# Re-timing the self-attention pipeline: value projection, layer norm, tile turns and context splits moved to other slots

A Trainium2 kernel in raw Bass, reviewed for correctness before it was run.

## The reference

~~~python
import numpy as np
import jax
import jax.numpy as jnp
def _softmax(x, axis=-1):
    return jax.nn.softmax(x, axis=axis)
def _gelu(x):
    return jax.nn.gelu(x, approximate=True)
def _silu(x):
    return jax.nn.silu(x)
def _sigmoid(x):
    return jax.nn.sigmoid(x)
def _layernorm(x, axis=-1, eps=1e-05):
    m = jnp.mean(x, axis=axis, keepdims=True)
    v = jnp.var(x, axis=axis, keepdims=True)
    return (x - m) / jnp.sqrt(v + eps)
def _scatter_add(tgt, idx, src, axis=0):
    return tgt.at[idx].add(src)
def _segment_sum(src, seg, n):
    return jax.ops.segment_sum(src, seg, n)
kernel_name = 'mk_decoder_postln_d1_seqx_r4_5496be'
def setup_inputs(seed: int=0):
    np.random.seed(seed)
    _w = jnp.asarray
    def _rec_inputs():
        import jax
        import jax.numpy as jnp
        _rk = jax.random.key(seed)
        x = -0.0003929 + 0.9999 * jax.random.normal(jax.random.fold_in(_rk, 1), (8, 112, 512), jnp.float32)
        _lenS = 112 - jax.random.randint(jax.random.fold_in(_rk, 7), (8,), 0, max(1, 112 // 4) + 1, jnp.int32)
        _lenS2 = 375 - jax.random.randint(jax.random.fold_in(_rk, 8), (8,), 0, max(1, 375 // 4) + 1, jnp.int32)
        _ctx_1024P = jax.random.normal(jax.random.fold_in(_rk, 11), (8, 16, 256), jnp.float32)
        _ctx_1024c = jax.random.dirichlet(jax.random.fold_in(_rk, 511), 0.3 * jnp.ones((16,), jnp.float32), (8, 375))
        _ctx_1024t = jnp.einsum('bsk,bkd->bsd', _ctx_1024c, _ctx_1024P)
        _ctx_1024t = _ctx_1024t * jax.lax.rsqrt(jnp.mean(jnp.square(_ctx_1024t)) + 1e-12) * 0.953939
        ctx_1024 = 0.000227908 + 0.99994 * (_ctx_1024t + 0.3 * jax.random.normal(jax.random.fold_in(_rk, 611), (8, 375, 256), jnp.float32))
        return (x, ctx_1024)
    x, ctx_1024 = _rec_inputs()
    def _L0_attn_setup():
        import jax, jax.numpy as jnp
        import numpy as np
        DIM = 512
        N_HEADS = 16
        HEAD_DIM = DIM // N_HEADS
        WINDOW = 64
        B, S = (2, 512)
        key = jax.random.key(seed)
        kx, kq, kk, kv, ko = jax.random.split(key, 5)
        bound = 1.0 / np.sqrt(DIM)
        x = jax.random.normal(kx, (B, S, DIM), dtype=jnp.float32)
        wq = jax.random.uniform(kq, (DIM, DIM), jnp.float32, -bound, bound)
        wk = jax.random.uniform(kk, (DIM, DIM), jnp.float32, -bound, bound)
        wv = jax.random.uniform(kv, (DIM, DIM), jnp.float32, -bound, bound)
        wo = jax.random.uniform(ko, (DIM, DIM), jnp.float32, -bound, bound)
        return {'x': x, 'wq': wq, 'wk': wk, 'wv': wv, 'wo': wo}
    _L0_attn_all = _L0_attn_setup()
    _L0_attn_in = {k: v for k, v in _L0_attn_all.items() if k in ('wq', 'wk', 'wv', 'wo')}
    del _L0_attn_all
    def _L0_xattn_setup():
        import jax, jax.numpy as jnp
        import numpy as np
        EPS = 1e-05
        def rmsnorm(x, g, eps=EPS):
            var = jnp.mean(jnp.square(x), axis=-1, keepdims=True)
            return x * jax.lax.rsqrt(var + eps) * g
        key = jax.random.key(seed)
        ks = jax.random.split(key, 8)
        B, Sq, Skv = (2, 1024, 128)
        dim, cdim, H, D = (512, 256, 16, 128)
        inner = H * D
        s = lambda f: 1.0 / np.sqrt(f)
        return {'hidden_states': jax.random.normal(ks[0], (B, Sq, dim), jnp.float32), 'encoder_hidden_states': jax.random.normal(ks[1], (B, Skv, cdim), jnp.float32), 'Wq': jax.random.normal(ks[2], (dim, inner), jnp.float32) * s(dim), 'Wk': jax.random.normal(ks[3], (cdim, inner), jnp.float32) * s(cdim), 'Wv': jax.random.normal(ks[4], (cdim, inner), jnp.float32) * s(cdim), 'Wo': jax.random.normal(ks[5], (inner, dim), jnp.float32) * s(inner), 'gq': jnp.ones((D,), jnp.float32), 'gk': jnp.ones((D,), jnp.float32)}
    _L0_xattn_all = _L0_xattn_setup()
    _L0_xattn_in = {k: v for k, v in _L0_xattn_all.items() if k in ('Wq', 'Wk', 'Wv', 'Wo', 'gq', 'gk')}
    del _L0_xattn_all
    def _L0_ffn_setup():
        import jax, jax.numpy as jnp
        import numpy as np
        TOPK = 2
        N_EXPERTS = 8
        ROUTE_SCALE = 1.0
        key = jax.random.key(seed)
        ks = jax.random.split(key, 7)
        B, T, C = (4, 512, 512)
        H = 352
        HS = 704
        E = N_EXPERTS
        s = 0.02
        return {'x': jax.random.normal(ks[0], (B, T, C), jnp.float32), 'gate_w': jax.random.normal(ks[1], (E, C), jnp.float32) * s, 'gate_bias': jnp.zeros((E,), jnp.float32), 'shared_gw': jax.random.normal(ks[2], (2 * HS, C), jnp.float32) * s, 'shared_dw': jax.random.normal(ks[3], (C, HS), jnp.float32) * s, 'up_w': jax.random.normal(ks[4], (E, 2 * H, C), jnp.float32) * s, 'down_w': jax.random.normal(ks[5], (E, C, H), jnp.float32) * s}
    _L0_ffn_all = _L0_ffn_setup()
    _L0_ffn_in = {k: v for k, v in _L0_ffn_all.items() if k in ('gate_w', 'gate_bias', 'shared_gw', 'shared_dw', 'up_w', 'down_w')}
    del _L0_ffn_all
    return {'x': x, 'ctx_1024': ctx_1024, 'L0_attn_wq': _L0_attn_in['wq'], 'L0_attn_wk': _L0_attn_in['wk'], 'L0_attn_wv': _L0_attn_in['wv'], 'L0_attn_wo': _L0_attn_in['wo'], 'L0_xattn_Wq': _L0_xattn_in['Wq'], 'L0_xattn_Wk': _L0_xattn_in['Wk'], 'L0_xattn_Wv': _L0_xattn_in['Wv'], 'L0_xattn_Wo': _L0_xattn_in['Wo'], 'L0_xattn_gq': _L0_xattn_in['gq'], 'L0_xattn_gk': _L0_xattn_in['gk'], 'L0_ffn_gate_w': _L0_ffn_in['gate_w'], 'L0_ffn_gate_bias': _L0_ffn_in['gate_bias'], 'L0_ffn_shared_gw': _L0_ffn_in['shared_gw'], 'L0_ffn_shared_dw': _L0_ffn_in['shared_dw'], 'L0_ffn_up_w': _L0_ffn_in['up_w'], 'L0_ffn_down_w': _L0_ffn_in['down_w']}
def reference(x, ctx_1024, L0_attn_wq, L0_attn_wk, L0_attn_wv, L0_attn_wo, L0_xattn_Wq, L0_xattn_Wk, L0_xattn_Wv, L0_xattn_Wo, L0_xattn_gq, L0_xattn_gk, L0_ffn_gate_w, L0_ffn_gate_bias, L0_ffn_shared_gw, L0_ffn_shared_dw, L0_ffn_up_w, L0_ffn_down_w):
    import jax
    import jax.numpy as jnp
    def _L0_attn_ref(x, wq, wk, wv, wo):
        import jax, jax.numpy as jnp
        import numpy as np
        DIM = 512
        N_HEADS = 16
        HEAD_DIM = DIM // N_HEADS
        WINDOW = 64
        B, S = (2, 512)
        b, s, d = x.shape
        scale = HEAD_DIM ** (-0.5)
        q = (x @ wq.T).reshape(b, s, N_HEADS, HEAD_DIM)
        k = (x @ wk.T).reshape(b, s, N_HEADS, HEAD_DIM)
        v = (x @ wv.T).reshape(b, s, N_HEADS, HEAD_DIM)
        scores = jnp.einsum('bihd,bjhd->bhij', q, k) * scale
        idx = jnp.arange(s)
        mask = idx[None, :] - idx[:, None] > WINDOW // 2
        scores = jnp.where(mask[None, None, :, :], -jnp.inf, scores)
        attn = jax.nn.softmax(scores, axis=-1)
        out = jnp.einsum('bhij,bjhd->bihd', attn, v).reshape(b, s, d)
        return out @ wo.T
    def _L0_xattn_ref(hidden_states, encoder_hidden_states, Wq, Wk, Wv, Wo, gq, gk):
        import jax, jax.numpy as jnp
        import numpy as np
        EPS = 1e-05
        def rmsnorm(x, g, eps=EPS):
            var = jnp.mean(jnp.square(x), axis=-1, keepdims=True)
            return x * jax.lax.rsqrt(var + eps) * g
        B, Sq, _ = hidden_states.shape
        Skv = encoder_hidden_states.shape[1]
        D = gq.shape[0]
        H = Wq.shape[1] // D
        scale = 1.0 / np.sqrt(D)
        q = (hidden_states @ Wq).reshape(B, Sq, H, D)
        k = (encoder_hidden_states @ Wk).reshape(B, Skv, H, D)
        v = (encoder_hidden_states @ Wv).reshape(B, Skv, H, D)
        q = rmsnorm(q, gq)
        k = rmsnorm(k, gk)
        scores = jnp.einsum('bqhd,bkhd->bhqk', q, k) * scale
        attn = jax.nn.softmax(scores, axis=-1)
        out = jnp.einsum('bhqk,bkhd->bqhd', attn, v)
        out = out.reshape(B, Sq, H * D)
        return out @ Wo
    def _L0_ffn_ref(x, gate_w, gate_bias, shared_gw, shared_dw, up_w, down_w):
        import jax, jax.numpy as jnp
        import numpy as np
        TOPK = 2
        N_EXPERTS = 8
        ROUTE_SCALE = 1.0
        B, T, C = x.shape
        xf = x.reshape(-1, C)
        yg = xf @ shared_gw.T
        y, g = jnp.split(yg, 2, axis=-1)
        shared = jax.nn.silu(g) * y @ shared_dw.T
        scores = jax.nn.sigmoid(xf @ gate_w.T)
        _, topk_idx = jax.lax.top_k(scores + gate_bias, TOPK)
        w = jnp.take_along_axis(scores, topk_idx, axis=-1)
        w = w / jnp.sum(w, axis=-1, keepdims=True) * ROUTE_SCALE
        out = jnp.zeros_like(xf)
        for e in range(N_EXPERTS):
            we = jnp.sum(jnp.where(topk_idx == e, w, 0.0), axis=-1)
            gu = xf @ up_w[e].T
            g_e, u_e = jnp.split(gu, 2, axis=-1)
            h = jax.nn.silu(g_e) * u_e
            out = out + h @ down_w[e].T * we[:, None]
        return (shared + out).reshape(B, T, C)
    x = _layernorm(x + _L0_attn_ref(x, L0_attn_wq, L0_attn_wk, L0_attn_wv, L0_attn_wo), axis=-1)
    x = _layernorm(x + _L0_xattn_ref(x, ctx_1024, L0_xattn_Wq, L0_xattn_Wk, L0_xattn_Wv, L0_xattn_Wo, L0_xattn_gq, L0_xattn_gk), axis=-1)
    x = _layernorm(x + _L0_ffn_ref(x, L0_ffn_gate_w, L0_ffn_gate_bias, L0_ffn_shared_gw, L0_ffn_shared_dw, L0_ffn_up_w, L0_ffn_down_w), axis=-1)
    return x
_drawn_inputs = setup_inputs
def setup_inputs(seed=0):
    import zlib
    import numpy as np
    out = dict(_drawn_inputs(seed))
    spreads = {'L0_xattn_gq': (1.0, 0.2), 'L0_xattn_gk': (1.0, 0.2), 'L0_ffn_gate_bias': (0.0, 0.318)}
    factors = {'L0_attn_wq': 3.611, 'L0_attn_wk': 3.188}
    for name, (base, spread) in spreads.items():
        noise = np.random.default_rng([zlib.crc32(name.encode()), seed]).standard_normal(out[name].shape)
        drawn = base * np.exp(spread * noise) if base else spread * noise
        out[name] = jnp.asarray(drawn.astype(out[name].dtype))
    for name, factor in factors.items():
        out[name] = (out[name] * factor).astype(out[name].dtype)
    return out
~~~

## The kernel before

This version passed the check below.

Parts that the change does not touch are left out, as marked.

~~~python
from contextlib import ExitStack
import concourse.bass as bass
from concourse import mybir
F32 = mybir.dt.float32
F32R = mybir.dt.float32r
U32 = mybir.dt.uint32
ALU = mybir.AluOpType
ACT = mybir.ActivationFunctionType
AX_X = mybir.AxisListType.X
P = 128
BANK = 512
B, T, D = 8, 112, 512
TOK = B * T
DC = D // P
HALF = B // 2
HT = HALF * T
LN_EPS = 1e-5
RMS_EPS = 1e-5
MASKED = -1.0e30
SA_HEADS, SA_DH, WINDOW = 16, 32, 64
QUAD = P // SA_DH
QUADS = SA_HEADS // QUAD
SA_SCALE = float(SA_DH) ** -0.5
XA_HEADS, XA_DH = 16, 128
KV, CD = 375, 256
CC = CD // P
KT_N = 3
KT = KV // KT_N
KVP = KV + 1
PAIRS = XA_HEADS // 2
PW = 2 * XA_DH
XA_SCALE = float(XA_DH) ** -0.5
EXPERTS, HID, SHARED = 8, 352, 704
UNITS_E = EXPERTS + SHARED // HID
HID_TILES = [(0, P), (P, P), (2 * P, HID - 2 * P)]
HC = len(HID_TILES)
UPS = 2 * HC
TILES = TOK // P
UNIT_W = DC * 2 * HID + HC * D
CHUNK = 2 * HID
SLOT_TILES = 2 * TOK // P + EXPERTS - 1
HPAD = HC * P
def hold(eng, sem, i, per, n):
    if isinstance(i, int) and i * per + n <= 0:
        return
    eng.wait_ge(sem, i * per + n)
# ... lines 47 to 64 left out
def layer_norm_stages(env, sem, x, rows, tiles, groups=1):
# ... lines 66 to 71 left out
    def power(pool, g):
        start, end = ([0] + ends)[g], ends[g]
        part = rstd[0:rows, start:end]
        pool.wait_ge(sem["ln_mean"], end)
        pool.tensor_scalar(part, mv[0:rows, start:end, 1], LN_EPS, None, ALU.add).then_inc(sem["ln_eps"], 1)
        pool.wait_ge(sem["ln_eps"], g + 1)
        pool.tensor_tensor(part, part, half[0:rows, start:end], ALU.pow).then_inc(sem["ln_pow"], 1)
    def apply(dve, t):
        dve.wait_ge(sem["ln_pow"], 1 + sum(t >= end for end in ends))
# ... lines 81 to 102 left out
LN_SEMS = ["ln_stat", "ln_mean", "ln_eps", "ln_pow", "ln_done"]
TURN_SEMS = ["turned", "turn_hi", "turn_lo"]
XA_FIRST_SEMS = """q_ready q_hi_done q_sq_done q_lo_done k_ready k_sq_done kss_done kms_done kinv_done khat_done nat_raw_0_loaded
    wq_loaded wk_loaded gains_loaded gain_ready wq_hi_done wq_lo_done wk_hi_done wk_lo_done""".split()
EX_FIRST_SEMS = """up_0_loaded down_0_loaded up_hi_done up_lo_v up_lo_g down_hi_done down_lo_done""".split()
LAND_CTX = 2 * CC * B * KV
LAND_XA = LAND_CTX + 2 * 512 + 3 * 1024 + 512
def land_views(nc):
    def views(user, wanted):
        with ExitStack() as es:
            return {n: es.enter_context(nc.sbuf_tensor(f"{user}_{n}", [P] + shape, dt))[:] for n, shape, dt in wanted}
# ... lines 114 to 122 left out
FRONT = 2 * 2 * TOK + 2 * HT + 2 * KT_N * PW
def front_views(nc):
    wanted = [("qT_hi", [2, TOK], F32R), ("qT_lo", [2, TOK], F32R), ("q_sq", [2, HT], F32), ("k_sq", [KT_N * PW], F32),
              ("k_hat", [KT_N * PW], F32), ("kT_place", [2 * 2 * KVP], F32), ("nat_raw", [2, KT_N * CD], F32)]
    with ExitStack() as es:
        return {n: es.enter_context(nc.sbuf_tensor("front_" + n, [P] + shape, dt))[:] for n, shape, dt in wanted}
def expert_views(nc):
    F, E, NB = F32, EXPERTS, SLOT_TILES
# ... lines 131 to 143 left out
    for raw, dt in (("raw", F32), ("low", F32R)):
        with ExitStack() as es:
            for n, shape, kind in front + [(raw, [2, UNIT_W], dt)] + blocks:
                part = es.enter_context(nc.sbuf_tensor(f"ex_{raw}_{n}", [P] + shape, kind))[:]
                v.setdefault(n, part)
            for n, shape in (("gu_ps", [2, 2, BANK]), ("et_ps", [2, BANK]), ("ey_ps", [2, BANK])):
                v.setdefault(n, es.enter_context(nc.psum_tensor(f"ex_{raw}_{n}", [P] + shape, F32))[:])
    v["logitsT"] = v["logitsT"][0:E]
    return v
def self_attention(nc, env, xT, x, ctxT, wvT, w_quads, w_pairs, ctx_nat, gains):
    N = QUADS * B
    LOWEST = -3.0e38
    resid, xT_hi, xT_lo, ident = env["resid"], env["xT_hi"], env["xT_lo"], env["ident"]
    ctx, wv_hi, wv_lo = env["ctx"], env["wv_hi"], env["wv_lo"]
    SPAN = HALF + 1
    with ExitStack() as es:
        def sb(name, shape, dt=F32):
            return es.enter_context(nc.sbuf_tensor("sa_" + name, shape, dt))
        def ps(name, shape):
            return es.enter_context(nc.psum_tensor("sa_" + name, shape, F32))
        qT, kT = sb("qT", [P, QUADS, TOK]), sb("kT", [P, QUADS, TOK])
        mask = sb("mask", [P, QUAD, T])
        masked = sb("masked", [P, 2, QUAD, T])
        V = sb("V", [P, 3, D])
# ... lines 168 to 171 left out
        probsT = sb("probsT", [P, 2, QUAD * T])
        oT_hi, oT_lo = sb("oT_hi", [P, QUADS, SPAN * T], F32R), sb("oT_lo", [P, QUADS, SPAN * T], F32R)
        row_max = sb("row_max", [P, 2, QUAD])
        row_sum, inv_sum = sb("row_sum", [P, 2, QUAD]), sb("inv_sum", [P, 2, QUAD])
# ... lines 176 to 182 left out
            sum_ready exp_done inv_ready probs_done probsT_ready probsT_copied o_ready oT_hi_done oT_lo_done y_ready
            y_added""".split() + LN_SEMS + TURN_SEMS
        names += [f"{w}_{what}" for w in ("wq", "wk") for what in ("0_loaded", "1_loaded", "hi_done", "lo_done")]
        names += [f"{array}_{c}_loaded" for array in ("wv", "xT") for c in range(DC)]
        sem = {n: es.enter_context(nc.semaphore("sa_" + n)) for n in names}
        first = env["xa_first"]
        st, mv, rstd, half = env["ln_stats"], env["ln_mv"], env["ln_rstd"], env["neg_half"]
        turn, turn_high, turn_low = turn_stages(nc, env, sem, sem["ln_done"], [proj_ps])
        block = es.enter_context(nc.Block())
        k_view = scores_ps[0:KT, 1:1 + KT_N, 0:PW]
        q_view = [scores_ps[:, 0, 0:HT], probsT_ps[:, 0:HT]]
        qT_hi, qT_lo, q_sq, k_sq, k_hat = (env[n] for n in "qT_hi qT_lo q_sq k_sq k_hat".split())
        ctx_raw = xT_raw[:].rearrange("p c t -> p (c t)")[:, 0:CC * HALF * KV].rearrange("p (c t) -> p c t", c=CC)
        wo_raw = wv_raw
        WHICH = {"wq": 0, "wk": 1}
        PROJ = [(0, 0, 0), (0, 0, 1), (0, 1, 0), (0, 1, 1), (1, 0, 0), (1, 0, 1), (1, 1, 0), (2, 0, 0), (2, 0, 1), (1, 1, 1),
                (2, 1, 0), (2, 1, 1), (3, 0, 0), (3, 0, 1), (3, 1, 0), (3, 1, 1)]
        PROJ_SLOTS = {0: (4, 7), 1: (7, 10), 2: (10, 15), 3: (15, 16)}
        ctx_slots = {8: 0, 10: 1, 12: 2, 14: 3, 28: 4, 30: 5}
        wo_slots = {3: 0, 4: 1, 5: 2, 6: 3}
        def wait(eng, name, n):
            if n > 0:
                eng.wait_ge(sem[name], n)
        def proj_done(q, g):
            return max(PROJ.index((q, g, 0)), PROJ.index((q, g, 1))) + 1
        def all_proj(q):
            return max(n for n, (quad, _, _) in enumerate(PROJ) if quad == q) + 1
        def proj_bank(n):
            return (proj_ps, y_ps)[n % 2]
        def copies_in(s):
            first, last = PROJ_SLOTS.get(s - 1, (0, 0))
            late = [last - 1] if last > first else []
            first, last = PROJ_SLOTS.get(s, (0, 0))
            return late, list(range(first, last - 1))
        def wo_part(buf, q):
            return buf[:, q // 2, q % 2, :]
        def places(buf, q, b):
            view = buf[:, q, :].rearrange("p (r t) -> p r t", t=T)
            if b == HALF:
                return view[:, 0:SPAN:HALF, :]
            at = b % HALF
            return view[:, at:at + 1, :]
        def o_copies(u):
            n = 2 if u // QUADS == HALF else 1
            return o_ps[:, 0:T].unsqueeze(1).broadcast_to([P, n, T])
        def tile_cols(t):
            at = t * P - (HALF * T if t >= HALF else 0)
            return slice(at, at + P)
        def ends_tile(u):
            b, q = divmod(u, QUADS)
            return b - 1 if q == QUADS - 1 and 1 <= b < B else None
        def values_in(s):
            if s == QUADS:
                return 1, range(DC)
            if QUADS < s <= QUADS + 2:
                return 2, (2 * (s - QUADS) - 2, 2 * (s - QUADS) - 1)
            b, part = divmod(s + QUADS, QUADS)
            return (b, ((0,), (1, 2), (3,))[part]) if 3 <= b < B and part < 3 else None
        def ctx_part(k):
            half, b = divmod(k, HALF)
            return ctx_raw[:, :, b * KV:(b + 1) * KV], half
        @block.sync
        def _(sp):
            def load_w(w, q):
                wait(sp, w + "_lo_done", q - 1)
                sp.dma_start(w_raw[:, q % 2, WHICH[w], :], w_quads[q, :, WHICH[w], :]).then_inc(sem[f"{w}_{q % 2}_loaded"], 16)
            load_w("wq", 0)
            load_w("wk", 0)
            for c in range(DC):
                sp.dma_start(xT_raw[:, c, :], xT[:, c, :]).then_inc(sem[f"xT_{c}_loaded"], 16)
            for c in range(DC):
                sp.dma_start(wv_raw[:, c, :], wvT[:, c, :]).then_inc(sem[f"wv_{c}_loaded"], 16)
            load_w("wq", 1)
            load_w("wk", 1)
            load_w("wq", 2)
# ... lines 258 to 264 left out
            sp.dma_start(ctx_raw, ctxT[:, :, 0:HALF * KV]).then_inc(sem["ctx_loaded"], 16)
            sp.wait_ge(sem["wo_lo_done"], QUADS)
            sp.dma_start(env["wk_raw"].rearrange("p a n -> p (a n)"), w_pairs[0, :, 4 * PW:6 * PW]).then_inc(first["wk_loaded"], 16)
            sp.dma_start(env["wq_raw"].rearrange("p a n -> p (a n)"), w_pairs[0, :, 0:4 * PW]).then_inc(first["wq_loaded"], 16)
# ... lines 269 to 274 left out
        def _(pool):
# ... lines 276 to 286 left out
            def power(t):
                part = rstd[:, t:t + 1]
                wait(pool, "ln_mean", t + 1)
                pool.tensor_scalar(part, mv[:, t:t + 1, 1], LN_EPS, None, ALU.add).then_inc(sem["ln_eps"], 1)
                wait(pool, "ln_eps", t + 1)
                pool.tensor_tensor(part, part, half[:, t:t + 1], ALU.pow).then_inc(sem["ln_pow"], 1)
            def scaled(u):
                wait(pool, "inv_ready", u + 1)
                pool.tensor_tensor(probs[0:T, u % 3], probs[0:T, u % 3],
                                   inv_sum[0:T, u % 2, :].unsqueeze(2).broadcast_to([T, QUAD, T]),
                                   ALU.mult).then_inc(sem["probs_done"], 1)
            def weights_low(w):
                pool.wait_ge(first[w + "_hi_done"], 1)
                pool.tensor_tensor(env[w + "_lo"], env[w + "_raw"], env[w + "_hi"].bitcast(F32),
                                   ALU.subtract).then_inc(first[w + "_lo_done"], 1)
            for s in range(N):
                u = s - 2
                if u >= 0:
                    scaled(u)
                t = ends_tile(s - 7)
                if t is not None:
                    power(t)
                u = s
                wait(pool, "max_ready", QUAD * (u + 1))
                pool.tensor_tensor(masked[0:T, u % 2], masked[0:T, u % 2],
                                   row_max[0:T, u % 2, :].unsqueeze(2).broadcast_to([T, QUAD, T]),
                                   ALU.subtract).then_inc(sem["shifted_done"], 1)
                if s == 19:
                    weights_low("wk")
                if s == 23:
                    weights_low("wq")
                if s == 25:
                    pool.wait_ge(first["gains_loaded"], 16)
                    pool.tensor_scalar(env["gain"][:], env["gain_in"][:, 0:1], env["gain_in"][:, 1:2], XA_SCALE * XA_DH, ALU.mult,
                                       ALU.mult).then_inc(first["gain_ready"], 1)
            scaled(N - 2)
            scaled(N - 1)
            power(TILES - 2)
# ... lines 325 to 332 left out
            for k in (6, 7):
                part, _ = ctx_part(k)
                wait(pool, "ctx_hi_done", k + 1)
                pool.tensor_tensor(ctx[:, k, CC:2 * CC, :], part, ctx[:, k, 0:CC, :].bitcast(F32),
                                   ALU.subtract).then_inc(sem["ctx_lo_done"], 1)
        @block.scalar
        def _(act):
# ... lines 340 to 349 left out
            def copy_values(b):
                wait(act, "v_ready", b + 1)
                wait(act, "o_ready", QUADS * (b - 2))
                act.copy(V[0:T, b % 3, :], proj_ps[0:T, :]).then_inc(sem["v_copied"], 1)
            split_hi("wq", 0)
# ... lines 355 to 374 left out
            def outputs_high(u):
                b, q = divmod(u, QUADS)
                wait(act, "o_ready", u + 1)
                if b >= HALF:
                    wait(act, "y_ready", QUADS * (b - 3) + q - 3)
                act.copy(places(oT_hi, q, b), o_copies(u)).then_inc(sem["oT_hi_done"], 1)
            def copy_probsT(u):
# ... lines 382 to 384 left out
            def context_high(k):
                part, g = ctx_part(k)
                wait(act, "ctx_loaded", 16 * (g + 1))
                if g == 1:
                    wait(act, "v_ready", B)
                act.copy(ctx[:, k, 0:CC, :], part).then_inc(sem["ctx_hi_done"], 1)
            def queries_out(h):
                act.wait_ge(first["q_ready"], h + 1)
                act.activation(qT_hi[:, h, 0:HT], q_view[h], ACT.Copy, scale=env["gain"][:, 0:1]).then_inc(first["q_hi_done"], 1)
                act.activation(q_sq[:, h, :], q_view[h], ACT.Square).then_inc(first["q_sq_done"], 1)
            for s in range(N):
                late, early = copies_in(s)
                for n in late:
                    copy_projection(n)
                if s == 2:
                    split_hi("wq", 3)
                    split_hi("wk", 3)
                if s >= 1:
                    exponentials(s - 1)
                if s >= 3:
                    outputs_high(s - 3)
                if s >= 2:
                    copy_probsT(s - 2)
                for n in early:
                    copy_projection(n)
                t = ends_tile(s - 8)
                if t is not None:
                    wait(act, "v_ready", min(t + 2, B))
                    turn_high(act, t)
                made = values_in(s)
                if made is not None and made[1][-1] == DC - 1:
                    copy_values(made[0])
                if s in ctx_slots:
                    context_high(ctx_slots[s])
                if s in (17, 21):
                    w = "wk" if s == 17 else "wq"
                    act.wait_ge(first[w + "_loaded"], 16)
                    act.copy(env[w + "_hi"], env[w + "_raw"]).then_inc(first[w + "_hi_done"], 1)
                if s in wo_slots:
                    q = wo_slots[s]
                    wait(act, "wo_loaded", 16)
                    wait(act, "proj_ready", all_proj(2 + q // 2))
                    act.copy(wo_part(qk_hi, q), wo_raw[:, q, :]).then_inc(sem["wo_hi_done"], 1)
            exponentials(N - 1)
# ... lines 429 to 443 left out
        def _(dve):
# ... lines 445 to 464 left out
            split_lo("wk", 2)
            def add_output(t):
                if t == 0:
                    wait(dve, "x_loaded", 16)
                wait(dve, "y_ready", QUADS * (t + 1))
                dve.tensor_tensor(resid[:, t, :], resid[:, t, :], y_ps[:], ALU.add).then_inc(sem["y_added"], 1)
            def outputs_low(u):
                b, q = divmod(u, QUADS)
                wait(dve, "oT_hi_done", u + 1)
                dve.tensor_tensor(places(oT_lo, q, b), o_copies(u), places(oT_hi, q, b).bitcast(F32),
                                  ALU.subtract).then_inc(sem["oT_lo_done"], 1)
            def sums(u):
# ... lines 477 to 480 left out
                dve.reciprocal(inv_sum[0:T, u % 2, :], row_sum[0:T, u % 2, :]).then_inc(sem["inv_ready"], 1)
            def means(t):
                wait(dve, "y_added", t + 1)
                dve.bn_stats(st[:, t, :], resid[:, t, :]).then_inc(sem["ln_stat"], 1)
# ... lines 485 to 490 left out
            def context_low(k):
                part, _ = ctx_part(k)
                wait(dve, "ctx_hi_done", k + 1)
                dve.tensor_tensor(ctx[:, k, CC:2 * CC, :], part, ctx[:, k, 0:CC, :].bitcast(F32),
                                  ALU.subtract).then_inc(sem["ctx_lo_done"], 1)
            def queries_low(h):
                dve.wait_ge(first["q_sq_done"], h + 1)
                dve.scalar_tensor_tensor(out=qT_lo[:, h, 0:HT], in0=q_view[h], scalar=env["gain"][:, 0:1],
                                         in1=qT_hi[:, h, 0:HT].bitcast(F32), op0=ALU.mult,
                                         op1=ALU.subtract).then_inc(first["q_lo_done"], 1)
            for s in range(N):
                u = s
                wait(dve, "scores_ready", u + 1)
                wait(dve, "exp_done", u - 1)
                wait(dve, "shifted_done", u - 1)
                for r in range(QUAD):
                    dve.tensor_tensor_reduce(out=masked[0:T, u % 2, r, :], in0=scores_ps[0:T, r, 0:T], in1=mask[0:T, r, :], scale=1.0,
                                             scalar=LOWEST, op0=ALU.add, op1=ALU.max,
                                             accum_out=row_max[0:T, u % 2, r:r + 1]).then_inc(sem["max_ready"], 1)
                t = ends_tile(s - 5)
                if t is not None:
                    add_output(t)
                if s == 2:
                    split_lo("wq", 3)
                    split_lo("wk", 3)
                if s >= 3:
                    outputs_low(s - 3)
                if s >= 1:
                    sums(s - 1)
                t = ends_tile(s - 6)
                if t is not None:
                    means(t)
                t = ends_tile(s - 7)
                if t is not None:
                    normalise(t)
                if s in wo_slots:
                    q = wo_slots[s]
                    wait(dve, "wo_hi_done", q + 1)
                    dve.tensor_tensor(wo_part(qk_lo, q), wo_raw[:, q, :], wo_part(qk_hi, q).bitcast(F32),
                                      ALU.subtract).then_inc(sem["wo_lo_done"], 1)
                t = ends_tile(s - 8)
                if t is not None:
                    turn_low(dve, t)
                if s - 1 in ctx_slots:
                    context_low(ctx_slots[s - 1])
            add_output(TILES - 2)
            sums(N - 1)
            outputs_low(N - 3)
            outputs_low(N - 2)
            means(TILES - 2)
            dve.wait_ge(first["k_sq_done"], 2)
            dve.tensor_reduce(env["k_ss"][0:KT, :], k_sq[0:KT, :].rearrange("p (a d) -> p a d", d=XA_DH), AX_X,
                              ALU.add).then_inc(first["kss_done"], 1)
            normalise(TILES - 2)
            outputs_low(N - 1)
            add_output(TILES - 1)
            means(TILES - 1)
            dve.wait_ge(first["kinv_done"], 1)
            dve.tensor_tensor(k_hat[0:KT, :].rearrange("p (a h d) -> p a h d", a=KT_N, h=2),
                              k_view.rearrange("p a (h d) -> p a h d", h=2),
                              env["k_inv"][0:KT, :].rearrange("p (a h) -> p a h", h=2).unsqueeze(3).broadcast_to([KT, KT_N, 2, XA_DH]),
                              ALU.mult).then_inc(first["khat_done"], 2)
            normalise(TILES - 1)
            dve.wait_ge(first["gain_ready"], 1)
            queries_low(0)
            turn_low(dve, TILES - 2)
            queries_low(1)
            turn_low(dve, TILES - 1)
        @block.tensor
        def _(pe):
# ... lines 561 to 595 left out
            def scores(u):
                b, q = divmod(u, QUADS)
                wait(pe, "proj_copied", max(4, proj_done(q, b // HALF)))
                wait(pe, "max_ready", QUAD * u)
# ... lines 600 to 604 left out
            def outputs(u):
                b, q = divmod(u, QUADS)
                wait(pe, "probsT_copied", u + 1)
                wait(pe, "v_copied", b + 1)
# ... lines 609 to 614 left out
            def turn_probs(u):
# ... lines 616 to 619 left out
                mm.then_inc(sem["probsT_ready"], 1)
            def output_product(u):
                b, q = divmod(u, QUADS)
                t = b - 1
                wait(pe, "wo_lo_done", q + 1)
# ... lines 625 to 628 left out
                three_products(pe, y_ps[:], oT_hi[:, q, tile_cols(t)], oT_lo[:, q, tile_cols(t)], wo_part(qk_hi, q),
                               wo_part(qk_lo, q), q == 0, q == QUADS - 1).then_inc(sem["y_ready"], 1)
            def first_keys(tiles):
                pe.wait_ge(first["wk_lo_done"], 1)
# ... lines 633 to 639 left out
                mm.then_inc(first["k_ready"], 1)
            def first_queries(h):
                pe.wait_ge(first["wq_lo_done"], 1)
                wait(pe, "turn_lo", HALF)
                wait(pe, "max_ready", QUAD * N)
                if h == 1:
                    wait(pe, "probsT_copied", N)
                w = slice(h * XA_DH, (h + 1) * XA_DH)
                for c in range(DC):
                    mm = three_products(pe, q_view[h], env["wq_hi"][:, c, w], env["wq_lo"][:, c, w],
                                        xT_hi[:, c, 0:HT], xT_lo[:, c, 0:HT], c == 0, c == DC - 1)
                mm.then_inc(first["q_ready"], 1)
            for s in range(N):
                scores(s)
                if s >= 3:
                    outputs(s - 3)
                if s >= 2 and s in PROJ_SLOTS:
                    turn_probs(s - 2)
                t = ends_tile(s - 8)
                if t is not None:
                    wait(pe, "v_copied", min(t + 5, B))
                    turn(pe, t)
                for n in range(*PROJ_SLOTS.get(s, (0, 0))):
                    project_all(n)
                made = values_in(s)
                if made is not None:
                    values(*made)
                u = s - 4
                if u >= QUADS:
                    output_product(u)
                if s >= 2 and s not in PROJ_SLOTS:
                    turn_probs(s - 2)
            first_keys((0,))
            outputs(N - 3)
            output_product(N - 4)
            turn_probs(N - 2)
            first_keys((1, 2))
            outputs(N - 2)
            output_product(N - 3)
            turn_probs(N - 1)
            output_product(N - 2)
            outputs(N - 1)
            output_product(N - 1)
            first_queries(0)
            turn(pe, TILES - 2)
            first_queries(1)
            turn(pe, TILES - 1)
    return sorted(handle.num for handle in sem.values())
def cross_and_experts(nc, env, w_pairs, ctx_nat, ctx_split, gateT, gate_bias, w_units, sorted_x, sorted_y, out, ended):
    LAG, HEAD = 5, B + 4
    N = PAIRS * B
    E, NB = EXPERTS, SLOT_TILES
    UNIT_A, UNIT_B = EXPERTS, EXPERTS + 1
    LAST_U = NB + 1
    RING = 3
# ... lines 695 to 698 left out
    with ExitStack() as es:
        def sb(name, shape, dt=F32):
            return es.enter_context(nc.sbuf_tensor("xa_" + name, shape, dt))
        def ps(name, shape):
            return es.enter_context(nc.psum_tensor("xa_" + name, shape, F32))
# ... lines 704 to 748 left out
        sem = {n: es.enter_context(nc.semaphore("xa_" + n)) for n in names}
        sem.update(env["xa_first"])
        names_x = """gate_loaded consts_set more_consts gate_hi_done gate_lo_done logitsT_ready logitsT_copied logits_ready
            logits_exp router places_ready owner_ready slots_ready cleared xb_turned xb_hi_done xb_lo_done
            up_ready silu_done mul_done h_hi_done h_lo_done h_turned
            hT_done y_ready y_taken y_stored combined stored""".split()
        names_x += [f"{part}_{k}_loaded" for part in ("up", "down") for k in range(1, RING)]
        names_x += [f"x_{k}_loaded" for k in range(2)] + [f"y_{k}_stored" for k in range(2)]
        names_x += [f"scattered_{t}" for t in range(TILES)]
        names_x += [f"got_{k}" for k in range(2 * TILES)]
        xs = {n: es.enter_context(nc.semaphore("ex_" + n)) for n in names_x + LN_SEMS}
        xs.update(env["ex_first"])
        out_stat, out_power, out_apply = layer_norm_stages(env, xs, resid, P, TILES, groups=TILES)
        GATHERS = 2 * TILES
        UP, DOWN = slice(0, DC * CHUNK), slice(DC * CHUNK, UNIT_W)
# ... lines 764 to 767 left out
        SPARE = (LAST_U - 2) % RING
        def got_at(n):
            return got[:, n, :] if n < 6 else raw[SPARE][:, (n - 6) * D:(n - 5) * D]
        CLEARS = NB // 3
# ... lines 772 to 781 left out
        def proj_after(s):
            p = {1: 2, 3: 3, 5: 4, 7: 5}.get(s % B)
            if p is None or 4 * (s // B) + p >= 4 * PAIRS:
                return None
            return 4 * (s // B) + p
        def squares_after(s):
            k = {0: 0, 4: 1}.get(s % B)
            if s == 0 or k is None or 2 * (s // B) + k >= 2 * PAIRS:
                return None
            return 2 * (s // B) + k
# ... lines 792 to 811 left out
        def _(sp):
# ... lines 813 to 824 left out
            def load_weights(q, name):
                raw, cols = {name: (raw, cols) for raw, name, cols in loads}[name]
                if not isinstance(q, int) or q > 0:
                    sp.wait_ge(sem[name + "_lo_done"], q)
                sp.dma_start(raw[:, :, :].rearrange("p a n -> p (a n)"), w_pairs[q, :, cols]).then_inc(sem[name + "_loaded"], 16)
# ... lines 830 to 923 left out
        def _(pool):
# ... lines 925 to 952 left out
            def slot(s, i):
                if s % B == 4 and s // B + 1 < PAIRS:
                    q = s // B + 1
                    split_hi(pool, i, q, "wq", wq_raw, wq_hi, "q_ready", 4, 4 * q)
                    split_lo(pool, i, q, "wq", wq_raw, wq_hi, wq_lo)
                if s % B == 3 and s // B < PAIRS:
                    split_hi(pool, i, s // B, "wv", wv_raw, wv_hi, "o_ready", HALF, HALF * (s // B))
                if s % B == 4 and s // B < PAIRS:
                    split_hi(pool, i, s // B, "wo", wo_raw, wo_hi, "y_ready", TILES, TILES * (s // B))
                u = s
                if u < N:
# ... lines 964 to 967 left out
                    pool.tensor_tensor(k_inv[0:KT, :], k_ms[0:KT, :], env["neg_half"][0:KT, 0:2 * KT_N],
                                       ALU.pow).then_inc(sem["kinv_done"], 1)
                if s % B == 7 and s // B + 1 < PAIRS:
                    q = s // B + 1
                    split_hi(pool, i, q, "wk", wk_raw, wk_hi, "k_ready", 2 * B, 2 * B * q)
# ... lines 973 to 992 left out
                k = squares_after(s)
                if k is not None:
                    query_scale(i, k)
            query_scale(0, 0)
# ... lines 997 to 1028 left out
            for n in range(GATHERS):
                t, k = divmod(n, 2)
                at = k * TILES + t
                pool.indirect_dma_start(got_at(n), None, sorted_y,
# ... lines 1033 to 1036 left out
        def _(act):
# ... lines 1038 to 1045 left out
            def slot(s, i):
# ... lines 1047 to 1086 left out
                j = joined_in(s)
                if j is not None:
                    hold(act, sem["o_ready"], i, HALF, j + 1)
                    hold(act, sem["y_ready"], i, TILES, TILES * (j // HALF - 1) + min(2 * (j % HALF) + 2, TILES))
                    act.copy(oT_hi[:, :, joined_cols(j)], o_view).then_inc(sem["oT_hi_done"], 1)
                p = proj_after(s)
                if p is not None:
                    queries_out(i, p)
                if s in (N - 4, N - 3):
# ... lines 1096 to 1117 left out
            def hidden_high(unit, k):
                g, c = divmod(k, HC)
                m = HID_TILES[c][1]
                act.wait_ge(xs["mul_done"], k + 1 if unit == 0 else UPS + NB + k + 1)
                if unit == 1 and k == 0:
                    act.wait_ge(xs["y_ready"], TILES)
                act.copy(h_hi[0:m, c, g * HT:(g + 1) * HT], h_full[0:m, k % 2, :]).then_inc(xs["h_hi_done"], 1)
# ... lines 1125 to 1194 left out
        def _(dve):
# ... lines 1196 to 1207 left out
            def slot(s, i):
                u = s - 3
                if 0 <= u < N:
                    hold(dve, sem["cT_hi_done"], i, B, u + 1)
                    part = slice(u % 2 * T, (u % 2 + 1) * T)
                    dve.tensor_tensor(cT_lo[:, :, :, part], c_view, cT_hi[:, :, :, part].bitcast(F32),
                                      ALU.subtract).then_inc(sem["cT_lo_done"], 1)
                u = s - 1
# ... lines 1216 to 1219 left out
                u = s - 5
                if 0 <= u < N and tile_of(u) is not None:
                    t = tile_of(u)
                    hold(dve, sem["y_ready"], i, TILES, tiles_by(u))
# ... lines 1224 to 1267 left out
                j = joined_in(s)
                if j is not None:
                    hold(dve, sem["oT_hi_done"], i, HALF, j + 1)
                    dve.tensor_tensor(oT_lo[:, :, joined_cols(j)], o_view, oT_hi[:, :, joined_cols(j)].bitcast(F32),
                                      ALU.subtract).then_inc(sem["oT_lo_done"], 1)
                if s % B == 3 and s // B < PAIRS:
                    split_lo(dve, i, s // B, "wv", wv_raw, wv_hi, wv_lo)
                if s % B == 4 and s // B < PAIRS:
                    split_lo(dve, i, s // B, "wo", wo_raw, wo_hi, wo_lo)
                if s % B == 7 and s // B + 1 < PAIRS:
                    split_lo(dve, i, s // B + 1, "wk", wk_raw, wk_hi, wk_lo)
                p = proj_after(s)
                if p is not None:
                    queries_out(i, p)
                k = squares_after(s)
                if k is not None:
                    mean_squares(i, k)
                if s in (N - 2, N - 1):
# ... lines 1286 to 1364 left out
            def hidden_low(unit, k):
                g, c = divmod(k, HC)
                m = HID_TILES[c][1]
                cols = slice(g * HT, (g + 1) * HT)
# ... lines 1369 to 1387 left out
            def combine(n):
                t, k = divmod(n, 2)
                dve.wait_ge(xs[f"got_{n}"], 16)
                dve.wait_ge(xs["y_taken"], t + 1)
# ... lines 1392 to 1395 left out
            def context_low(u):
                part = slice(u % 2 * T, (u % 2 + 1) * T)
                dve.wait_ge(sem["cT_hi_done"], u + 1)
                dve.tensor_tensor(cT_lo[:, :, :, part], c_view, cT_hi[:, :, :, part].bitcast(F32),
                                  ALU.subtract).then_inc(sem["cT_lo_done"], 1)
            def probs_low(u):
# ... lines 1402 to 1497 left out
        def _(pe):
# ... lines 1499 to 1551 left out
            def slot(s, i):
# ... lines 1553 to 1568 left out
                if 0 <= u < N:
                    read_out(s, i)
                    t = tile_of(u)
                    if t is not None:
                        hold(pe, sem["wo_lo_done"], i, 1, u // B + 1)
                        hold(pe, sem["oT_lo_done"], i, HALF, u // 2 + 1)
                        part = slice(t * P, (t + 1) * P)
                        for h in range(2):
                            mm = three_products(pe, y_ps[:], oT_hi[:, h, part], oT_lo[:, h, part], wo_hi[:, h, :],
                                                wo_lo[:, h, :], h == 0, h == 1)
                        mm.then_inc(sem["y_ready"], 1)
# ... lines 1580 to 1609 left out
                p, k, j = proj_after(s), squares_after(s), joined_in(s)
                if p is not None:
                    hold(pe, sem["y_added"], i, TILES, tiles_by(s - 5))
                    queries(i, p)
                if j is not None:
                    join(s, i, j)
                u = s - 2
                if 0 <= u < N:
                    context_of(u, i)
                if k is not None:
                    hold(pe, sem["y_added"], i, TILES, tiles_by(s - 5))
                    if j is not None:
                        hold(pe, sem["oT_lo_done"], i, HALF, j + 1)
                    sum_squares(i, k)
            def read_out(s, i):
                hold(pe, sem["y_added"], i, TILES, tiles_by(s - 6))
                p, k = proj_after(s - 1), squares_after(s - 1)
                if p is not None:
                    hold(pe, sem["q_lo_done"], i, 4, p + 1)
                if k is not None:
# ... lines 1630 to 1815 left out
def decoder_layer(nc, xT, x, ctxT, ctx_nat, wvT, w_quads, w_pairs, gains, gateT, gate_bias, w_units, out):
    sorted_x = nc.dram_tensor("sorted_x", (SLOT_TILES * P, D), F32, kind="Internal").ap()
    sorted_y = nc.dram_tensor("sorted_y", (SLOT_TILES * P, D), F32, kind="Internal").ap()
    ctx_split = nc.dram_tensor("ctx_split", (B // 2, KT, 2, 2, KT_N * CD), F32, kind="Internal").ap()
    with ExitStack() as es:
        def sb(name, shape, dt=F32):
            return es.enter_context(nc.sbuf_tensor(name, shape, dt))
# ... lines 1823 to 1840 left out
        for group, wanted in (("cross_norm", LN_SEMS + TURN_SEMS), ("xa_first", XA_FIRST_SEMS), ("ex_first", EX_FIRST_SEMS)):
            env[group] = {n: es.enter_context(nc.semaphore(f"{group}_{n}")) for n in wanted}
        ended = self_attention(nc, env, xT, x, ctxT, wvT, w_quads, w_pairs, ctx_nat, gains)
        cross_and_experts(nc, env, w_pairs, ctx_nat, ctx_split, gateT, gate_bias, w_units, sorted_x, sorted_y, out, ended)
def kernel(**inputs):
# ... lines 1846 to 1889 left out
    aps = [nc.dram_tensor(k, v.shape, mybir.dt.from_np(v.dtype), kind="ExternalInput").ap() for k, v in arrays.items()]
    out = nc.dram_tensor("out", (B, T, D), F32, kind="ExternalOutput").ap()
# ... lines 1892 to 1895 left out
~~~

## The change

The change tightens the software pipeline of the self-attention phase. The value projection of each batch from 3 on starts one slot earlier. In the loop, each token tile's residual add, layer norm and transposition also run one slot earlier, so one tile less of the residual add is left for the tail. On the tensor engine, the last output product of a tile goes ahead of the value projection so that the vector engine gets its sum sooner. The splitting of the cross-attention context into high and low parts is spread evenly, one part every four slots, instead of being bunched.

~~~diff
--- before.py
+++ after.py
@@ -197,9 +197,9 @@
         WHICH = {"wq": 0, "wk": 1}
         PROJ = [(0, 0, 0), (0, 0, 1), (0, 1, 0), (0, 1, 1), (1, 0, 0), (1, 0, 1), (1, 1, 0), (2, 0, 0), (2, 0, 1), (1, 1, 1),
                 (2, 1, 0), (2, 1, 1), (3, 0, 0), (3, 0, 1), (3, 1, 0), (3, 1, 1)]
         PROJ_SLOTS = {0: (4, 7), 1: (7, 10), 2: (10, 15), 3: (15, 16)}
-        ctx_slots = {8: 0, 10: 1, 12: 2, 14: 3, 28: 4, 30: 5}
+        ctx_slots = {7: 0, 11: 1, 15: 2, 19: 3, 23: 4, 27: 5}
         wo_slots = {3: 0, 4: 1, 5: 2, 6: 3}
         def wait(eng, name, n):
             if n > 0:
                 eng.wait_ge(sem[name], n)
@@ -235,9 +235,9 @@
             if s == QUADS:
                 return 1, range(DC)
             if QUADS < s <= QUADS + 2:
                 return 2, (2 * (s - QUADS) - 2, 2 * (s - QUADS) - 1)
-            b, part = divmod(s + QUADS, QUADS)
+            b, part = divmod(s + QUADS + 1, QUADS)
             return (b, ((0,), (1, 2), (3,))[part]) if 3 <= b < B and part < 3 else None
         def ctx_part(k):
             half, b = divmod(k, HALF)
             return ctx_raw[:, :, b * KV:(b + 1) * KV], half
@@ -302,9 +302,9 @@
             for s in range(N):
                 u = s - 2
                 if u >= 0:
                     scaled(u)
-                t = ends_tile(s - 7)
+                t = ends_tile(s - 6)
                 if t is not None:
                     power(t)
                 u = s
                 wait(pool, "max_ready", QUAD * (u + 1))
@@ -406,9 +406,9 @@
                 if s >= 2:
                     copy_probsT(s - 2)
                 for n in early:
                     copy_projection(n)
-                t = ends_tile(s - 8)
+                t = ends_tile(s - 7)
                 if t is not None:
                     wait(act, "v_ready", min(t + 2, B))
                     turn_high(act, t)
                 made = values_in(s)
@@ -506,39 +506,38 @@
                 for r in range(QUAD):
                     dve.tensor_tensor_reduce(out=masked[0:T, u % 2, r, :], in0=scores_ps[0:T, r, 0:T], in1=mask[0:T, r, :], scale=1.0,
                                              scalar=LOWEST, op0=ALU.add, op1=ALU.max,
                                              accum_out=row_max[0:T, u % 2, r:r + 1]).then_inc(sem["max_ready"], 1)
-                t = ends_tile(s - 5)
-                if t is not None:
-                    add_output(t)
                 if s == 2:
                     split_lo("wq", 3)
                     split_lo("wk", 3)
                 if s >= 3:
                     outputs_low(s - 3)
                 if s >= 1:
                     sums(s - 1)
-                t = ends_tile(s - 6)
+                t = ends_tile(s - 5)
                 if t is not None:
                     means(t)
-                t = ends_tile(s - 7)
+                t = ends_tile(s - 6)
                 if t is not None:
                     normalise(t)
                 if s in wo_slots:
                     q = wo_slots[s]
                     wait(dve, "wo_hi_done", q + 1)
                     dve.tensor_tensor(wo_part(qk_lo, q), wo_raw[:, q, :], wo_part(qk_hi, q).bitcast(F32),
                                       ALU.subtract).then_inc(sem["wo_lo_done"], 1)
-                t = ends_tile(s - 8)
+                t = ends_tile(s - 7)
                 if t is not None:
                     turn_low(dve, t)
+                t = ends_tile(s - 4)
+                if t is not None:
+                    add_output(t)
                 if s - 1 in ctx_slots:
                     context_low(ctx_slots[s - 1])
-            add_output(TILES - 2)
             sums(N - 1)
             outputs_low(N - 3)
+            means(TILES - 2)
             outputs_low(N - 2)
-            means(TILES - 2)
             dve.wait_ge(first["k_sq_done"], 2)
             dve.tensor_reduce(env["k_ss"][0:KT, :], k_sq[0:KT, :].rearrange("p (a d) -> p a d", d=XA_DH), AX_X,
                               ALU.add).then_inc(first["kss_done"], 1)
             normalise(TILES - 2)
@@ -654,19 +653,21 @@
                 if s >= 3:
                     outputs(s - 3)
                 if s >= 2 and s in PROJ_SLOTS:
                     turn_probs(s - 2)
-                t = ends_tile(s - 8)
+                t = ends_tile(s - 7)
                 if t is not None:
                     wait(pe, "v_copied", min(t + 5, B))
                     turn(pe, t)
                 for n in range(*PROJ_SLOTS.get(s, (0, 0))):
                     project_all(n)
+                u = s - 4
+                if u >= QUADS and s % QUADS == QUADS - 1:
+                    output_product(u)
                 made = values_in(s)
                 if made is not None:
                     values(*made)
-                u = s - 4
-                if u >= QUADS:
+                if u >= QUADS and s % QUADS < QUADS - 1:
                     output_product(u)
                 if s >= 2 and s not in PROJ_SLOTS:
                     turn_probs(s - 2)
             first_keys((0,))
~~~

## The check

The check is the build for the chip, then a run in the instruction-level simulator with its race detector on. The run must end, and the outputs must be finite and agree with the reference within bounds. The ways it can end:

A. it passes
B. a data race: two accesses to the same memory (SBUF, PSUM or DRAM) that nothing orders, a PSUM bank conflict among them
C. a semaphore race: a wait that different increments can meet, or an increment or clear that is not ordered with a wait and can change what the wait sees
D. deadlock or hang: instructions wait on each other for ever, whether the build finds the cycle, the simulator stops, or the run times out
E. NaN or inf turns up in an output or on the way
F. wrong values: finite, but they differ from the reference by more than the check allows
G. a read of memory that was never written or still holds another tile's data, or an access out of bounds
H. the build refuses the kernel: no space, an operand or instruction that the hardware rules do not allow, or a check of the builder such as low-precision accumulation
I. the chip stops the program with an error

## The review, before the run

Constants: `N` = 32, `QUADS` = 4, `B` = 8, `HALF` = 4, `TILES` = 7. `ends_tile(u)` gives tiles 0 to 6 at u = 7, 11, ..., 31.

**Tile chain.**
- The new DVE slots for tile t are add 4t+11, means 4t+12, normalise 4t+13 and turn_low 4t+14. Pool `power` runs at 4t+13; the PE turn and ACT `turn_high` run at 4t+14.
- Tile 5's add now falls at s = 31, so removing `add_output(TILES - 2)` from the tail keeps `y_added` at seven. Means, power, normalise and turn still cover tiles 0 to 4 in the loop and 5 and 6 after it.
- `add_output(t)` at slot 4t+11 needs `y_ready` 4(t+1). PE issues `output_product(4t+7)` in that same slot, because `s % QUADS == QUADS - 1` selects the early branch. It needs `outputs_low(4t+7)` from DVE slot 4t+10. No cycle.
- The two branches are disjoint and together cover every u from 4 to 27 once. The tail does 28 to 31.

**`proj_ps`.**
- Values for b ≥ 3 now occupy slots 4b-5, 4b-4 and 4b-3. Turns fall at s % 4 == 2, when no value group is open.
- `wait(pe, "v_copied", min(t + 5, B))` still names the last batch finished: slot 14, b = 4, count 5.
- Values and turns both moved by one slot, so their relative order is kept.
- `copy_values(b)` at slot 4b-3 needs `o_ready` 4(b-2), which PE reaches at slot 4b-6. Safe.
- `turn_high` overwrites tile t of `xT_hi` after `v_ready` t+2, which is long past.

**Context splits, the place that deserves the least trust.**
- Parts 4 and 5 moved from slots 28 and 30 to 23 and 27. For k = 4, `ctx_part` gives g = 1, so ACT runs `if g == 1: wait(act, "v_ready", B)`. In slot 23 it needs `v_ready` ≥ 8.
- `v_ready` counts finished batches (`copy_values` waits for b+1), so 8 means that batch 7 is complete. `values_in(23)` = divmod(28, 4) = (7, 0), slot 24 gives (7, 1), and slot 25 gives (7, 2), chunk 3. The eighth increment comes only in PE slot 25.
- PE slot 25 runs `scores(25)`, then `outputs(22)`, and only later `values(7, (3,))`. `outputs(22)` has `wait(pe, "probsT_copied", u + 1)`, that is 23.
- The 23rd increment is `copy_probsT(22)`, which ACT issues at `s - 2` = 22, that is slot 24. ACT is still in slot 23, with `copy_probsT(21)` as its last copy and the count at 22.
- So ACT slot 23 waits for PE slot 25, and PE slot 25 waits for ACT slot 24. Each engine runs its own stream in order (the Trainium skill, "PSUM — Partial Sum Buffer", calls the ScalarE queue strict FIFO and has matmuls complete in program order), so neither can step round its wait.
- The rest follows. DVE completes the maxima of slot 24, then waits in `outputs_low(21)` for `oT_hi_done` 22 from ACT slot 24. Pool stops in slot 25 at `scaled(23)`, waiting for `inv_ready` 24. No other engine supplies the missing increments.
- Before the change, values for b = 7 ended in slot 26 and part 4 was taken in slot 28, so the wait was already met. Moving the values one slot earlier does not cover moving the split five slots earlier.
- Parts 0 to 3 need only `ctx_loaded` 16. `context_low(3)` now falls in DVE slot 20, leaving room for the second load before slot 23. Part 5 at slot 27 would be fine by itself.

**Other risks.** Arithmetic, shapes, dtypes and allocations are untouched. Part 0 is split in slot 7 instead of 8, and part of the memory layout is not shown, so a small chance of an overlap remains. The wait cycle needs no hidden line beyond the evident counting of `v_ready` and `probsT_copied`.

A 3%, B 2%, C 1%, D 92%, E 0.5%, F 0.5%, G 0.5%, H 0.3%, I 0.2%.

Forecast: D.

## The result

The version deadlocked.

~~~text
DeadlockException: Deadlock detected!
simulate(): machine quiescent with 20 timeline(s) still parked — deadlock:
  core 0 I-1116: parked on SemWait { wait: SyncWait { sync_type: semaphore, id: 160, ant_name: Some("sa_oT_hi_done"), wait_mode: sem_ge_imm, wait_value: Some(22), wait_reg: None }, receive_overhead_ns: 7 }
  core 0 I-1118: parked on DeviceAcquire { device: Engine { engine: DVE, component: WAIT_STAGE }, role: OTHER, parts: DeviceParts { mask: 65535, mode: 0 } }
  core 0 I-1120: parked on DeviceAcquire { device: Engine { engine: DVE, component: WAIT_STAGE }, role: OTHER, parts: DeviceParts { mask: 65535, mode: 0 } }
  core 0 I-213: parked on SemWait { wait: SyncWait { sync_type: semaphore, id: 155, ant_name: Some("sa_inv_ready"), wait_mode: sem_ge_imm, wait_value: Some(24), wait_reg: None }, receive_overhead_ns: 35 }
  core 0 I-215: parked on DeviceAcquire { device: Engine { engine: Pool, component: WAIT_STAGE }, role: OTHER, parts: DeviceParts { mask: 65535, mode: 0 } }
  core 0 I-217: parked on DeviceAcquire { device: Engine { engine: Pool, component: WAIT_STAGE }, role: OTHER, parts: DeviceParts { mask: 65535, mode: 0 } }
  core 0 I-219: parked on DeviceAcquire { device: Engine { engine: Pool, component: WAIT_STAGE }, role: OTHER, parts: DeviceParts { mask: 65535, mode: 0 } }
  core 0 I-221: parked on DeviceAcquire { device: Engine { engine: Pool, component: WAIT_STAGE }, role: OTHER, parts: DeviceParts { mask: 65535, mode: 0 } }
  core 0 I-223: parked on DeviceAcquire { device: Engine { engine: Pool, component: WAIT_STAGE }, role: OTHER, parts: DeviceParts { mask: 65535, mode: 0 } }
  core 0 I-2256: parked on SemWait { wait: SyncWait { sync_type: semaphore, id: 158, ant_name: Some("sa_probsT_copied"), wait_mode: sem_ge_imm, wait_value: Some(23), wait_reg: None }, receive_overhead_ns: 12 }
  core 0 I-225: parked on DeviceAcquire { device: Engine { engine: Pool, component: WAIT_STAGE }, role: OTHER, parts: DeviceParts { mask: 65535, mode: 0 } }
  core 0 I-227: parked on DeviceAcquire { device: Engine { engine: Pool, component: WAIT_STAGE }, role: OTHER, parts: DeviceParts { mask: 65535, mode: 0 } }
  core 0 I-229: parked on DeviceAcquire { device: Engine { engine: Pool, component: WAIT_STAGE }, role: OTHER, parts: DeviceParts { mask: 65535, mode: 0 } }
  core 0 I-237: parked on DeviceAcquire { device: Engine { engine: Pool, component: ISSUE_QUEUE }, role: OTHER, parts: DeviceParts { mask: 65535, mode: 0 } }
  core 0 I-575: parked on SemWait { wait: SyncWait { sync_type: sem
~~~

## The repair

A later version passed the same check. Against the failing version:

~~~diff
--- before.py
+++ after.py
@@ -192,19 +192,19 @@
         k_view = scores_ps[0:KT, 1:1 + KT_N, 0:PW]
         q_view = [scores_ps[:, 0, 0:HT], probsT_ps[:, 0:HT]]
         qT_hi, qT_lo, q_sq, k_sq, k_hat = (env[n] for n in "qT_hi qT_lo q_sq k_sq k_hat".split())
         ctx_raw = xT_raw[:].rearrange("p c t -> p (c t)")[:, 0:CC * HALF * KV].rearrange("p (c t) -> p c t", c=CC)
         wo_raw = wv_raw
         WHICH = {"wq": 0, "wk": 1}
         PROJ = [(0, 0, 0), (0, 0, 1), (0, 1, 0), (0, 1, 1), (1, 0, 0), (1, 0, 1), (1, 1, 0), (2, 0, 0), (2, 0, 1), (1, 1, 1),
                 (2, 1, 0), (2, 1, 1), (3, 0, 0), (3, 0, 1), (3, 1, 0), (3, 1, 1)]
         PROJ_SLOTS = {0: (4, 7), 1: (7, 10), 2: (10, 15), 3: (15, 16)}
-        ctx_slots = {7: 0, 11: 1, 15: 2, 19: 3, 23: 4, 27: 5}
+        ctx_slots = {7: 0, 11: 1, 15: 2, 19: 3, 27: 4, 29: 5}
         wo_slots = {3: 0, 4: 1, 5: 2, 6: 3}
         def wait(eng, name, n):
             if n > 0:
                 eng.wait_ge(sem[name], n)
         def proj_done(q, g):
             return max(PROJ.index((q, g, 0)), PROJ.index((q, g, 1))) + 1
         def all_proj(q):
             return max(n for n, (quad, _, _) in enumerate(PROJ) if quad == q) + 1
         def proj_bank(n):
~~~

## Why

The fault is the new slot table read together with one guard that was already there. The table is `ctx_slots = {7: 0, 11: 1, 15: 2, 19: 3, 23: 4, 27: 5}`. For k = 4, `ctx_part` computes `divmod(4, 4)` = (1, 0) and returns the first as g, so `context_high(4)` reaches `if g == 1:` and `wait(act, "v_ready", B)`. ScalarE now asks for `v_ready` ≥ 8 in its slot 23.

`v_ready` counts batches: `copy_values` waits for `b + 1`. The value 8 therefore means that batch 7 is projected. With the new `divmod(s + QUADS + 1, QUADS)`, batch 7 has its parts in slots 23, 24 and 25. By that count the eighth increment comes from TensorE's slot 25; the body of `values` is on lines left out.

The two streams, in code order:

- **ScalarE, slot 23:** `copy_probsT(21)`, then `context_high(4)`, which waits. **Slot 24:** `exponentials(23)`, `outputs_high(21)`, `copy_probsT(22)`.
- **TensorE, slot 25:** `scores(25)`, then `outputs(22)`, and only afterwards `values(7, (3,))`.

`outputs(22)` has `wait(pe, "probsT_copied", u + 1)`, that is 23. That increment is `copy_probsT(22)`, which stands behind ScalarE's wait. The increment that ScalarE needs stands behind TensorE's wait. This closes the cycle.

The message fits the trace. I-2256 is parked on `sa_probsT_copied` ≥ 23, which is TensorE in `outputs(22)`. I-1116 is parked on `sa_oT_hi_done` ≥ 22, which is VectorE in `outputs_low(21)` of slot 24; its producer `outputs_high(21)` is in ScalarE's slot 24. I-213 is parked on `sa_inv_ready` ≥ 24, which is the Pool engine in `scaled(23)` of slot 25, fed by `sums(23)` in VectorE's slot 24. That call comes after the stuck `outputs_low(21)`.

These values also bracket ScalarE. TensorE has passed `outputs(21)`, so `copy_probsT(21)` in ScalarE's slot 23 is done. `outputs_high(21)` in slot 24 is not. Between the two, in the lines shown, stand `context_high(4)` and `exponentials(23)`. Pool has finished the shift of slot 24, so `exponentials(23)` has its shifted scores.

The repair is one line, `ctx_slots = {7: 0, 11: 1, 15: 2, 19: 3, 27: 4, 29: 5}`. Part 4 moves from slot 23 to 27. By then ScalarE has issued `copy_probsT(22)` in slot 24. It has also run `copy_values(7)` in slot 25, and that call itself waits for `v_ready` 8. The guard in `context_high(4)` is already met when it is reached. `v_ready` and its wait stay in place, so this cures the order and does not merely silence the check.

Moving part 5 from 27 to 29 was not needed to break this cycle: slot 27 already lies after slot 25. But slot 27 now holds part 4, so part 5 needs a later slot; 29 keeps two slots between the last two parts. The earlier value projection, tile chain and output product all remain in the version that passed, so they are not enough to cause the deadlock. Any slot for part 4 from 25 on would meet the same guard by the same count.

Two things are not settled. The printed message breaks off at I-575 before it names the semaphore, so ScalarE's own parked wait is inferred. The second load of the context is on a line left out, so it is not shown whether `ctx_loaded` had reached 32 in slot 23. The `v_ready` cycle is sufficient without it.

## On a chip

Yes, the kernel would hang on a chip, because the cycle lies in the kernel's own semaphore waits: ScalarE and TensorE each wait for an increment that comes later in the other's stream. The Trainium skill, "Debugging Trainium Hangs", lists unsatisfiable semaphore waits among the causes of kernel hangs; no run on a chip is shown.

## The review in hindsight

The forecast was right in letter and in cause. The deciding step was to turn the guard `if g == 1: wait(act, "v_ready", B)` into a slot number on each side. `values_in(25)` gives the last part of batch 7, while the new table takes part 4 in slot 23. The review then looked at what stands in front of `values(7, (3,))` in TensorE's slot 25 and found `outputs(22)`, which depends on a copy in ScalarE's slot 24. Without that second step, the lag of two slots would have shown a late wait and not yet a cycle.

Its predicted stopping points agree with the message: `probsT_copied` at 23, `oT_hi_done` at 22 and `inv_ready` at 24. By the same count it rightly held that part 5 in slot 27 was harmless in itself, though that was not run. One statement that no printed line confirms is that the second context load had room to finish before slot 23, since that load is on a line left out; nothing in the conclusion rests on it.

## What to carry to other kernels

When work is moved to an earlier slot of a hand-scheduled pipeline, check every wait inside the moved call, including those that only some indices reach: here only the parts with `g == 1` waited for all the values. Turn the awaited count into the producer's slot and place in code order, then list what the producer's engine must pass before it. If any of those waits needs, directly or through another engine, an increment that the waiting engine issues after its own wait, the kernel deadlocks. Spreading work evenly over slots cannot be safe unless each item's guard can be met without work that its own engine issues later.
